# A change to a kernel

A Trainium2 kernel in raw Bass. Each change is traced through the code before it is run; then its result is given, and at the end why.

## The kernel

This version passes the check below. Parts that the changes do not touch are left out, as marked.

~~~python
from contextlib import ExitStack
import concourse.bass as bass
from concourse import mybir
F32 = mybir.dt.float32
BF16 = mybir.dt.bfloat16
I32 = mybir.dt.int32
ALU = mybir.AluOpType
ACT = mybir.ActivationFunctionType
X = mybir.AxisListType.X
ds = bass.ds
P = 128
NIMG = 8
SIDE = 16
TOK = SIDE * SIDE
NTOK = NIMG * TOK
NT = NTOK // P
D = 192
C = 96
WS = 14
WIN = WS * WS
NH = 12
HD = 16
# ... lines 23 to 29 left out
HALF = 64
# ... lines 31 to 35 left out
HT = HID // P
FREQ = SIDE * (SIDE // 2 + 1)
FT = FREQ // 2
NE = 8
NTILE = 39
CAP = NTOK + P
FREE = NE * CAP
GROUPS = NT // 4
DX = D + 4
XB = 4
W1W = HT * P + HT // 2 * P + HT
BIG = -1.0e30
DOWN, UP = 122144, 181376
# ... lines 49 to 51 left out
MAX_BANKS = (0, 1, 7)
SCORE_BANKS = (2, 3, 4)
LINKS = 31
EARLY = 9
# ... lines 56 to 58 left out
def metaformer(nc, a, out):
    with ExitStack() as ctx:
# ... lines 61 to 66 left out
        ps = ctx.enter_context(nc.psum_tensor("ps", [P, 8, 512], F32))
# ... lines 68 to 71 left out
        xs_d = dram("xs_d", (FREE + P, DX))
# ... lines 73 to 129 left out
        xs = over_ao("xs", [P, XB, DX])
        wst = over_ao("wst", [P, 2, W1W])
# ... lines 132 to 147 left out
        down = memory(DOWN, UP)
        xn = down("xn", [P, 4, D])
        xf = down("xf", [P, 4, 2 * FREQ])
        y1 = down("y1", [CPLX, 4, 2 * FREQ])
        y2 = down("y2", [FT, 2, 2, 4 * C])
        ht = down("ht", [P, HT, 512])
        xh = down("xh", [P, 2, 512])
        xh_at = DOWN + 4 * (4 * D + 2 * 4 * 2 * FREQ + 16 * C + HT * 512)
        over_xh = memory(xh_at, xh_at + 4 * 2 * 512)
        ht_end = memory(xh_at - 2 * 4 * 4 * DX, xh_at)
        ab2 = down("ab2", [FT, 4 * C])
        gate = down("gate", [C, 2, NE])
        tri = down("tri", [P, P])
        ones = down("ones", [P, P])
        rev = down("rev", [P, 4, NE])
        step128 = down("step128", [P, NE, 40])
        scan0 = down("scan0", [P, NE, 4])
        first_slot = down("first_slot", [P, NE])
        places = down("places", [P, NT])
        slot_i = [down(f"slot_i{k}", [P, 2, 4], I32) for k in range(GROUPS)]
        place_i = down("place_i", [P, 2], I32)
        st4 = down("st4", [P, 4, 6])
        mv4 = down("mv4", [P, 4, 2])
        rstd4 = down("rstd4", [P, 4])
        g = {n: down("g_" + n, [P, 4, NE]) for n in
             ("logit", "sub", "exp", "prob", "eq", "one1", "one2", "rest", "both", "tot", "cum", "slot", "t")}
# ... lines 174 to 180 stand in the diff
        tile_slot = down("tile_slot_i", [P, 40], I32)
        texp_i = down("texp_i", [P, 40], I32)
        adds = down("adds", [P, 40])
        add_base = down("add_base", [P, 40])
        add_wait = down("add_wait_i", [P, 40], I32)
        wrow = down("wrow", [P, 2])
# ... lines 187 to 193 stand in the diff
                 "n1 t1 xt1_ok q1_ps k1_ps v1_ps q1_ok k1_ok v1_ok k1_out0 k1_out1 q1_out kp_out "
                 "rel_ps relh_ok relw_ok rel_out0 rel_out1 low_ok k1_low q1_low c_low0 c_low1 "
                 "const_in lb0 lb1 lf0 lf1 v_pair "
                 "m_ps m_red m_turned m_row_ok m_in t_ps t_exp pv o_zero o_tr o_rec o_nrm o_ok o_out o_last0 o_last1 "
                 "ao_in p_ps res n4 t4 xt4_ok h_ps h_ok f_ps "
                 "a_x a_xf a_p1 a_y1 a_p2 a_y2 a_out moe_in xz "
                 "n_stat n_aggr n_var n_sd n_inv g_n g_t g_xt g_ps gchain g_exp g_both g_col g_rank g_run g_slot g_tab sc0 sc1 "
                 "tchain free_in res_out0 res_out1 "
                 "xs_in0 xs_in1 xs_in2 xs_in3 e_t e_xt e_wc e_h e_g e_y e_yb e_place e_wd e_w e_ys added0 added1")
        s = {n: sem(n) for n in names.split()}
        from_one = ("xt1_ok q1_ok k1_ok k1_low v1_ok t1 k1_out0 k1_out1 o_ok t_exp pv o_out res t4 f_ps "
                    "a_x a_y2 a_out e_ys").split()
# ... lines 206 to 212 left out
        def rel_copies(eng, copy, r):
            kind = r % 2
            out_ = rels[:, kind, :].rearrange("p (b t) -> p b t", b=NIMG)
            for j in range(4):
                eng.wait_ge(s["rel_ps"], 4 * r + j + 1)
                bank = ps[0:84, 4 * kind + j, :]
                if kind == 0:
                    rows = bank.rearrange("p (r x) -> p r x", r=4)
                    n = NIMG * WS
                    copy(out_[:, :, 4 * WS * j:4 * WS * (j + 1)].rearrange("p b (r w) -> p r b w", r=4),
                         rows[:, :, 0:n].rearrange("p r (b w) -> p r b w", b=NIMG), "relh_ok")
                    copy(out_[:, :, MAINC + 8 * j:MAINC + 8 * (j + 1)].rearrange("p b (r w) -> p r b w", r=4),
                         rows[:, :, n:P].rearrange("p r (b w) -> p r b w", b=NIMG), "relh_ok")
                else:
                    cols = bank.rearrange("p (r b h) -> p r b h", r=4, b=NIMG)
                    full = out_[:, :, 0:MAINC].rearrange("p b (h w) -> p w b h", w=WS)
                    if j < 3:
                        copy(full[:, 4 * j:4 * j + 4], cols, "relw_ok")
                    else:
                        copy(full[:, 12:14], cols[:, 0:2], "relw_ok")
                        copy(out_[:, :, MAINC:].rearrange("p b (h w) -> p w b h", w=2), cols[:, 2:4], "relw_ok")
        def low_rows(n):
            return (qb[:, n, :], qa[:, n, :]), (kb[:, n, :], ka[:, n, :])
        def key_cols(b):
            return PAD0 + b * KBLK
        def head(e):
# ... lines 239 to 244 stand in the diff
                sp.sem_inc(s[name], 1)
            def tokens(j):
                sp.dma_start(x[:, 4 * j:4 * j + 4, :], a["xp"].rearrange("t p d -> p t d")[:, 4 * j:4 * j + 4, :]
                             ).then_inc(s[f"x_in{j}"], 16)
            tokens(0)
            sp.dma_start(ident[:], a["ident"]).then_inc(s["ident_in"], 16)
            sp.dma_start(wqkv[0:C], a["wqkv"][0:C]).then_inc(s["w1_in"], 16)
            sp.dma_start(wqkv[C:C + 1], a["wqkv"][C:C + 1]).then_inc(s["w1_in"], 16)
            for j in range(1, 4):
# ... lines 254 to 261 left out
            sp.dma_start(xs_d[FREE:, :], a["free_rows"]).then_inc(s["free_in"], 16)
            with sp.Fori(0, NIMG // 2) as it:
                for u in range(2):
                    sp.wait_ge(s["k1_low"], 1 + 2 * it + u + 1)
                    for gq in range(2):
                        sp.dma_start(k_d[0][gq * C:(gq + 1) * C, ds(PAD0 + KBLK * u + it * (2 * KBLK), KBLK)],
                                     kst[:, u, gq, :]).then_inc(s[f"k1_out{u}"], 16)
                        sp.dma_start(k_d[1][gq * C:(gq + 1) * C, ds(PAD0 + KBLK * u + it * (2 * KBLK), KBLK)],
# ... lines 270 to 287 left out
            def load_pair(p, n, low, queries_keys=True, positions=True):
                Q, K = (qb, kb) if low else (qa, ka)
                for e in range(2):
                    r = e * HALF
                    sq = s[("lb" if low else "lf") + str(n)]
                    if queries_keys:
                        sp.dma_start(Q[r:r + HD, n, :], q_d[low][ds(HD * e + 2 * HD * p, HD), :]).then_inc(sq, 16)
                        sp.dma_start(K[r:r + HD, n, :], k_d[low][ds(HD * e + 2 * HD * p, HD), :]).then_inc(sq, 16)
                    if positions:
                        for kind in range(2):
                            sp.dma_start(Q[r + HD + WS * kind:r + HD + WS * (kind + 1), n, :],
                                         rel_d[low][kind][ds(WS * e + 2 * WS * p, WS), :]).then_inc(sq, 16)
# ... lines 300 to 317 left out
            for e in range(2):
                for kind in range(2):
                    first = e * HALF + HD + WS * kind
                    sp.dma_start(qb[first:first + WS, 0, :], lowr[WS * e:WS * e + WS, kind, :]
# ... lines 322 to 334 left out
            def store_outputs(p, to_dram):
                sp.wait_ge(s["o_ok"], 1 + 2 * p + 2)
                for par in range(2):
                    for e in range(2):
# ... lines 339 to 342 left out
                        else:
                            first = HD * e + 2 * HD * p - C
                            dst = ao[first:first + HD, 1, :]
# ... lines 346 to 368 left out
                                     ).then_inc(s[f"o_last{k}"], 16)
            sp.wait_ge(s["o_out"], 1 + 64 * (NPAIR - 1))
            for k in range(2):
                sp.wait_ge(s[f"o_last{k}"], 64)
            for dst, name in ((gate, "gate"), (tri, "tri"), (rev, "rev"), (step128, "step128"),
                              (scan0, "scan0"), (first_slot, "first_slot"), (places, "places"), (add_base, "add_base")):
                sp.dma_start(dst[:], a[name]).then_inc(s["moe_in"], 16)
            sp.dma_start(ab2[:], a["ab2"].broadcast_to([FT, 4 * C])).then_inc(s["moe_in"], 16)
            for e in range(NE):
# ... lines 378 to 383 stand in the diff
                sp.dma_start(out[4 * group:4 * group + 4].rearrange("t p d -> p t d"), x[:, 4 * group:4 * group + 4, :]
                             ).then_inc(s[f"res_out{group // 2}"], 16)
            def first_slot_of(j):
                return sp.value_load(tile_slot[0:1, ds(j, 1)], min_val=0, max_val=FREE)
            def load_rows(j, b, first=None):
# ... lines 389 to 397 stand in the diff
            sp.wait_ge(s["sc0"], 16 * NT)
            for j in range(XB):
                load_rows(j, j)
            store_residual(2)
            store_residual(3)
# ... lines 403 to 418 stand in the diff
            for j in range(EARLY + 1, 3 * XB):
                sp.wait_ge(s["e_ys"], 1 + j - XB + 1)
                load_rows(j, j % XB)
            rounds = NTILE // XB - 1
            with sp.Fori(2, rounds) as it:
                for u in range(XB):
                    sp.wait_ge(s["e_ys"], 1 + XB * it + u + 1)
                    load_rows(XB * it + XB + u, u)
            for j in range(XB * (rounds + 1), NTILE):
                sp.wait_ge(s["e_ys"], 1 + j - XB + 1)
                load_rows(j, j % XB)
        @block.gpsimd
        def _(pool):
# ... lines 432 to 448 left out
            def values(p, nbuf):
                for lo, hi, rows in ((0, 2 * NIMG, 98), (2 * NIMG, 3 * NIMG + 1, P)):
                    nc.gpsimd.tensor_copy(
                        vp[0:rows, nbuf, lo:hi, :, 0:HD],
                        v_all[0:rows, lo:hi, ds(p * 32, 32)].rearrange("p k (e d) -> p k e d", e=2)
# ... lines 454 to 479 left out
                for nbuf in range(2):
                    pool.wait_ge(s["pv"], 1 + 10 * it + 5 * nbuf + 5)
                    values(2 * it + 2 + nbuf, nbuf)
            for k in range(2):
                pool.wait_ge(s[f"o_last{k}"], 64)
            nc.gpsimd.memset(ones[:], 1.0).then_inc(s["xz"], 1)
            def scatter(group, tiles):
                for t in tiles:
                    for k in range(2):
# ... lines 489 to 494 stand in the diff
                scatter(group, range(4))
            pool.wait_ge(s["g_tab"], 3)
            pool.wait_ge(s["res_out0"], 48)
            acc = out.rearrange("t p d -> (t p) d")
            for j in range(NTILE):
                u = j % 2
                if j == EARLY:
                    pool.wait_ge(s["g_tab"], 6)
                    pool.wait_ge(s["res_out1"], 32)
                if j >= 2:
                    pool.wait_ge(s[f"added{u}"], 16 * (j // 2))
                if j >= 3:
                    first = pool.value_load(add_wait[0:1, j:j + 1], min_val=16, max_val=16 * NTILE)
                pool.wait_ge(s["e_ys"], 1 + j + 1)
                if j >= 3:
                    pool.wait_ge(s[f"added{1 - u}"], first)
                elif j:
                    pool.wait_ge(s[f"added{1 - u}"], 16)
                nc.gpsimd.indirect_dma_start(
                    acc, bass.IndirectOffsetOnAxis(ap=place_i[:, j % 2:j % 2 + 1], axis=0), ys[:, j % 2, :], None,
                    compute_op=ALU.add).then_inc(s[f"added{u}"], 16)
                if j == 2:
                    pool.wait_ge(s["g_slot"], 2 * GROUPS)
                    pool.wait_ge(s["g_col"], 4 * GROUPS)
                if j in (2, 3):
                    scatter(GROUPS - 1, (2 * j - 4, 2 * j - 3))
            for u in range(2):
                pool.wait_ge(s[f"added{u}"], 16 * ((NTILE + 1 - u) // 2))
        @block.scalar
        def _(act):
            def copy(dst, src, done):
                nc.scalar.activation(dst, src, ACT.Copy).then_inc(s[done], 1)
# ... lines 527 to 539 left out
            def turned_image(i, u):
                act.wait_ge(s["t1"], 1 + i + 1)
                copy(xt1[0:C, u, :, 0:TOK], ps[0:C, u, :].rearrange("p (c t) -> p c t", c=2), "xt1_ok")
            def queries(i, u, first):
                act.wait_ge(s["q1_ps"], i + 1)
                copy(qt[:, :, ds(first, TOK)], ps[0:C, 2, :].rearrange("p (g t) -> p g t", g=2), "q1_ok")
# ... lines 546 to 554 left out
            copy(*low[0], "c_low1")
            queries(NIMG - 2, 0, (NIMG - 2) * TOK)
            copy(*low[1], "c_low1")
# ... lines 558 to 560 left out
            rel_copies(act, copy, 1)
# ... lines 562 to 578 left out
            rel_copies(act, copy, 3)
# ... lines 580 to 584 left out
            def turned_tokens(group):
                act.wait_ge(s["t4"], 1 + group + 1)
                for c in range(2):
                    copy(xt[:, c, :], ps[:, c, :], "xt4_ok")
            def turned_hidden(group):
                act.wait_ge(s["t4"], 1 + group + 1)
                for c in range(2):
                    copy(xh[:, c, :], ps[:, c, :], "xt4_ok")
# ... lines 593 to 599 left out
            def spectrum(it, chunks=(0, 1)):
                for c in chunks:
                    for part in range(2):
                        act.wait_ge(s["a_x"], 1 + it * 4 + 2 * c + part + 1)
                        rows = slice(HALF * part, HALF * part + HALF)
                        for e in range(2):
                            copy(xf[rows, 2 * c + e, :], ps[HALF * e:HALF * e + HALF, 2 + 2 * c + part, 0:2 * FREQ], "a_xf")
# ... lines 607 to 614 left out
            def turned_rows(group, bank=0):
                act.wait_ge(s["g_t"], group + 1)
                for c in range(2):
                    copy(xtm[:, c, :], ps[0:C, bank + c, :], "g_xt")
# ... lines 619 to 621 left out
            def mixing(it):
# ... lines 623 to 625 left out
                turned_tokens(it + GROUPS)
# ... lines 627 to 637 left out
            for it in range(GROUPS - 1):
                gelus(it)
                turned_hidden(it + 1)
            gelus(GROUPS - 1)
# ... lines 642 to 644 left out
            act.wait_ge(s["ones_ok"], 2)
            turned_tokens(GROUPS)
            spectrum(0)
            rectified(0)
            with act.Fori(1, GROUPS - 1) as it:
                mixing(it)
            mixing(GROUPS - 1)
            def gelu(j, u):
                act.wait_ge(s["e_h"], j + 1)
# ... lines 654 to 681 stand in the diff
        def _(dve):
            def stats(t):
                nc.vector.bn_stats(stat[:, ds(t, 1), :], x[:, ds(t, 1), :]).then_inc(s["stat_ok"], 1)
            mvf = mv[:].rearrange("p t k -> p (t k)")
            def normal(dst, t):
                return nc.vector.tensor_scalar(dst, x[:, ds(t, 1), :], mvf[:, ds(t * 2, 1)], rstd[:, ds(t, 1)],
                                               ALU.subtract, ALU.mult)
            parts, aggrs = [0], [0]
            def variances(n, lo, hi, eps):
# ... lines 691 to 695 left out
                nc.vector.tensor_scalar(rstd[:, lo:hi], mv[:, lo:hi, 1], eps, None, ALU.add).then_inc(s["var_ok"], 1)
# ... lines 697 to 718 left out
            def keys_values(i, u, outs, t2):
# ... lines 720 to 726 left out
                nc.vector.tensor_copy(v_all[0:98, ds(t2, 2), :],
                                      ps[0:98, 5, 0:2 * D].rearrange("p (k d) -> p k d", k=2)).then_inc(s["v1_ok"], 1)
                dve.wait_ge(s["v1_ps"], t2 + 2)
                nc.vector.tensor_copy(v_all[:, ds(i + 2 * NIMG, 1), :], ps[:, 6:7, 0:D]).then_inc(s["v1_ok"], 1)
# ... lines 731 to 744 left out
            def copy(dst, src, done):
                nc.vector.tensor_copy(dst, src).then_inc(s[done], 1)
            def relative(r):
                if r % 2 == 0:
                    if r >= 2:
                        dve.wait_ge(s["rel_out0"], 32)
                    rel_copies(dve, copy, r)
# ... lines 752 to 756 left out
                copy(lowr[:, r % 2, :], rels[:, r % 2, :], "low_ok")
# ... lines 758 to 772 left out
            def sums_out(p, k, step):
# ... lines 774 to 780 left out
                elif step == 2:
                    dve.wait_ge(s["o_rec"], done + 1)
                    nc.vector.tensor_tensor(by_block(onr[:])[:, :, 0:HD], by_block(ott[:])[:, :, 0:HD],
                                            rinv[:].unsqueeze(2).broadcast_to([P, 16, HD]), ALU.mult
# ... lines 785 to 790 left out
            def pair(p, n):
                first = p == 0
                for mu in range(MAX_AHEAD, 20):
                    step = mu - MAX_AHEAD - INVERT_AT
                    if 0 <= step < 4 and not first:
# ... lines 796 to 817 left out
            def onto_residual(t, bank, made, group_tile=None):
                xi = x[:, ds(t, 2), :]
                nc.vector.tensor_tensor(xi, xi, ps[:, bank, 0:2 * D].rearrange("p (k d) -> p k d", k=2), ALU.add
# ... lines 821 to 824 left out
                for k in range(2):
                    if group_tile is None:
                        stats(t + k)
                    else:
                        nc.vector.bn_stats(st4[:, group_tile + k, :], x[:, ds(t + k, 1), :]).then_inc(s["n_stat"], 1)
# ... lines 830 to 854 left out
            with dve.Fori(0, GROUPS - 1) as it:
# ... lines 856 to 861 left out
            residual("f_ps", NT // 2, GROUPS - 1)
            variances(3, NT - 4, NT, 1e-6)
            inv_std(NT - 4, NT)
            def biases(it):
                for k in range(4):
                    dve.wait_ge(s["a_p2"], it * 4 + k + 1)
                    nc.vector.tensor_tensor(y2[:, k // 2, k % 2, :], ps[0:FT, 2 + k, 0:4 * C], ab2[:], ALU.add
                                            ).then_inc(s["a_y2"], 1)
# ... lines 870 to 875 left out
            def per8(v):
                return v.unsqueeze(2).broadcast_to([P, 4, NE])
# ... lines 878 to 881 left out
            def mixed(it):
# ... lines 883 to 890 left out
                nc.vector.tensor_scalar(rstd4[:], mv4[:, :, 1], 1e-5, None, ALU.add).then_inc(s["n_var"], 1)
            def token_rows(group):
# ... lines 893 to 895 left out
                for k in range(4):
                    nc.vector.tensor_scalar(rows[group][:, k:k + 1, 0:D], x[:, ds(group * 4 + k, 1), :], mv4[:, k, 0:1],
                                            rstd4[:, k:k + 1], ALU.subtract, ALU.mult).then_inc(s["g_n"], 1)
                nc.vector.tensor_copy(rows[group][:, :, D], places[:, ds(group * 4, 4)]).then_inc(s["g_col"], 1)
            def largest(group):
                chain[0] = 0
                dve.wait_ge(s["g_ps"], group + 1)
                link(group, nc.vector.tensor_copy(flat(g["logit"]), ps[:, gate_bank(group), 0:4 * NE]))
                link(group, red(v4["max"][:], g["logit"][:], X, ALU.max))
                link(group, tt(g["sub"][:], g["logit"][:], per8(v4["max"][:]), ALU.subtract))
            def chosen(group, it=None):
                dve.wait_ge(s["g_exp"], group + 1)
                link(group, red(v4["sum"][:], g["exp"][:], X, ALU.add))
# ... lines 909 to 919 left out
                link(group, nc.vector.scalar_tensor_tensor(g["rest"][:], g["one1"][:], -2.0, g["prob"][:],
                                                           ALU.mult, ALU.add))
                pick("rest", "m2", "k2", "one2")
                tt(g["both"][:], g["one1"][:], g["one2"][:], ALU.add).then_inc(s["g_both"], 1)
            def shares(group):
                link(group, tt(v4["den"][:], v4["m1"][:], v4["m2"][:], ALU.add))
                link(group, nc.vector.tensor_scalar(v4["den"][:], v4["den"][:], 1e-9, None, ALU.add))
                link(group, nc.vector.reciprocal(v4["rden"][:], v4["den"][:]))
                link(group, tt(v4["w1"][:], v4["m1"][:], v4["rden"][:], ALU.mult))
                link(group, tt(v4["w2"][:], v4["m2"][:], v4["rden"][:], ALU.mult))
                nc.vector.tensor_copy(rows[group][:, :, D + 1], v4["w2"][:]).then_inc(s["g_col"], 1)
                tt(rows[group][:, :, D + 2], v4["w1"][:], v4["w2"][:], ALU.subtract).then_inc(s["g_col"], 1)
                nc.vector.tensor_copy(rows[group][:, :, D + 3], v4["k1"][:]).then_inc(s["g_col"], 1)
# ... lines 933 to 946 stand in the diff
                    nc.vector.tensor_copy(slot_i[group][:, k, :], v4[f"s{k + 1}"][:]).then_inc(s["g_slot"], 1)
                tt(v8["next"][:], v8["next"][:], by_expert(g["cum"])[:, :, 3], ALU.add).then_inc(s["g_run"], 1)
            steps = [0]
            def step(ins):
                steps[0] += 1
                ins.then_inc(s["tchain"], 1)
                dve.wait_ge(s["tchain"], steps[0])
            def table(lo, n):
                step(tt(above[:], v8["cnt"][:].unsqueeze(2).broadcast_to([P, NE, 16]), step128[:, :, 0:16], ALU.is_gt))
                step(red(v8["full"][:], above[:], X, ALU.add))
                step(nc.vector.tensor_scalar(v8["padded"][:], v8["full"][:], float(P), None, ALU.mult))
                step(nc.vector.tensor_tensor_scan(v8["end"][:], ones[:, 0:NE], v8["padded"][:], 0.0, ALU.mult, ALU.add))
                ends = v8["end"][:].unsqueeze(1).broadcast_to([P, n, NE])
                step(tt(ended[:, lo:lo + n], ends, step128[:, :, 0:n].rearrange("p e j -> p j e"), ALU.is_le))
                step(red(tile["ended"][:, lo:lo + n], ended[:, lo:lo + n], X, ALU.add))
# ... lines 962 to 964 left out
            def first_slots(lo, n):
                hops = v8["hop"][:].unsqueeze(1).broadcast_to([P, n, NE])
                step(tt(ended[:, lo:lo + n], ended[:, lo:lo + n], hops, ALU.mult))
                step(red(tile["begin"][:, lo:lo + n], ended[:, lo:lo + n], X, ALU.add))
                step(tt(tile["slot"][:, lo:lo + n], tile["begin"][:, lo:lo + n], step128[:, 0, 0:n], ALU.add))
                step(nc.vector.tensor_scalar(tile["slot"][:, lo:lo + n], tile["slot"][:, lo:lo + n], v8["taken"][:, 0:1],
                                             float(FREE), ALU.add, ALU.min))
                nc.vector.tensor_copy(tile_slot[:, lo:lo + n], tile["slot"][:, lo:lo + n]).then_inc(s["g_tab"], 1)
            def additions(lo, n):
                step(nc.vector.tensor_scalar(tile["rev"][:, lo:lo + n], tile["expert"][:, lo:lo + n], -1.0, float(NE),
                                             ALU.mult, ALU.add))
# ... lines 976 to 979 left out
                step(nc.vector.scalar_tensor_tensor(adds[:, a0:hi], adds[:, a0:hi], 16.0, add_base[:, a0:hi],
                                                    ALU.mult, ALU.add))
                nc.vector.tensor_copy(add_wait[:, a0:hi], adds[:, a0:hi]).then_inc(s["g_tab"], 1)
            def early_table():
                dve.wait_ge(s["g_run"], 2)
                step(nc.vector.scalar_tensor_tensor(v8["cnt"][:], v8["next"][:], 1.0 - P, first_slot[:],
                                                    ALU.add, ALU.subtract))
                step(nc.vector.memset(v8["taken"][:], 0.0))
                step(nc.vector.memset(v8["hop"][:], float(CAP)))
                table(0, EARLY)
                step(tt(v8["hop"][:], v8["hop"][:], v8["padded"][:], ALU.subtract))
                first_slots(0, EARLY)
                additions(0, EARLY)
                step(tt(v8["begin"][:], v8["end"][:], v8["padded"][:], ALU.subtract))
                step(nc.vector.tensor_scalar(v8["begin"][:], v8["begin"][:], -1.0, float(EARLY * P), ALU.mult, ALU.add))
                step(nc.vector.scalar_tensor_tensor(v8["taken"][:], v8["begin"][:], 0.0, v8["padded"][:],
                                                    ALU.max, ALU.min))
                step(tt(v8["start"][:], first_slot[:], v8["taken"][:], ALU.add))
                step(nc.vector.memset(v8["hop"][:], float(CAP)))
                step(tt(v8["hop"][:], v8["hop"][:], v8["taken"][:], ALU.subtract))
                step(tt(v8["hop"][:, 0:NE - 1], v8["hop"][:, 0:NE - 1], v8["taken"][:, 1:NE], ALU.add))
            def late_table():
                step(tt(v8["cnt"][:], v8["next"][:], v8["start"][:], ALU.subtract))
                table(EARLY, NTILE - EARLY)
            def late_slots():
                step(tt(v8["hop"][:], v8["hop"][:], v8["padded"][:], ALU.subtract))
                first_slots(EARLY, NTILE - EARLY)
                additions(EARLY, NTILE - EARLY)
            def expert_of(j):
                return dve.value_load(texp_i[0:1, ds(j, 1)], min_val=0, max_val=NE - 1)
            def weights(j, u, gelus, e=None):
# ... lines 1011 to 1014 left out
                nc.vector.tensor_copy(wst[:, u, :], w1e[:, ds(e, 1), :].rearrange("p o w -> p (o w)")
                                      ).then_inc(s["e_wc"], 1)
            def result(j, b, u, adds, e=None):
# ... lines 1018 to 1020 left out
                nc.vector.tensor_tensor(yb[:], ps[:, 5, 0:D], b2e[:, ds(e, 1), :].rearrange("p o d -> p (o d)"),
                                        ALU.add).then_inc(s["e_yb"], 1)
# ... lines 1023 to 1025 left out
                nc.vector.scalar_tensor_tensor(wrow[:, 0:1], xs[:, b, D + 3:D + 4], tile["rev"][:, ds(j, 1)],
                                               xs[:, b, D + 2:D + 3], ALU.is_equal, ALU.mult).then_inc(s["e_wd"], 1)
                dve.wait_ge(s["e_wd"], j + 1)
                tt(wrow[:, 1:2], wrow[:, 0:1], xs[:, b, D + 1:D + 2], ALU.add).then_inc(s["e_w"], 1)
                dve.wait_ge(s["e_w"], j + 1)
                nc.vector.tensor_scalar(ys[:, u, :], yb[:], wrow[:, 1:2], None, ALU.mult).then_inc(s["e_ys"], 1)
            def mixing(it, more):
# ... lines 1033 to 1036 left out
                else:
                    dve.wait_ge(s["g_tab"], 1)
                    experts.extend(expert_of(j) for j in range(EARLY))
# ... lines 1040 to 1052 left out
            nc.vector.tensor_copy(v8["next"][:], first_slot[:])
# ... lines 1054 to 1058 left out
            for it in range(1, GROUPS - 1):
                mixing(it, True)
            mixing(GROUPS - 1, False)
            def early_weights(j):
                weights(j, j % 2, HT * (j - 1), experts[j])
            def early_result(j):
                result(j, j % XB, j % 2, 16 * (j // 2) if j >= 2 else None, experts[j])
            last = GROUPS - 1
            token_rows(last)
            early_weights(2)
            early_result(0)
            largest(last)
            early_weights(3)
            chosen(last)
# ... lines 1073 to 1080 stand in the diff
            assert chain[0] == LINKS
            early_result(3)
            early_weights(6)
            dve.wait_ge(s["g_run"], GROUPS)
            late_table()
            early_result(4)
            early_weights(7)
            late_slots()
            early_result(5)
            early_weights(8)
            dve.wait_ge(s["g_tab"], 4)
            early_result(6)
            weights(EARLY, EARLY % 2, HT * (EARLY - 1))
            early_result(7)
            with dve.Fori(2, NTILE // XB) as it:
                for u in range(XB):
                    weights(XB * it + u + 2, u % 2, HT * (XB * it + u + 1))
                    result(XB * it + u, u, u % 2, (16 * XB // 2) * it + 16 * (u // 2))
            for j in range(XB * (NTILE // XB), NTILE):
                if j + 2 < NTILE:
                    weights(j + 2, j % 2, HT * (j + 1))
                result(j, j % XB, j % 2, 16 * (j // 2))
        @block.tensor
        def _(pe):
            mm = nc.tensor.matmul
            def two(dst, lhs, rhs):
                mm(dst, lhs(0)[0:C], rhs(0)[0:C], start=True, stop=False)
                return mm(dst, lhs(1), rhs(1), start=False, stop=True)
            pe.wait_ge(s["ident_in"], 16)
            pe.wait_ge(s["zero_ok"], 4)
            def turn_image(i, u, first=False):
                pe.wait_ge(s["n1"], 2 * i + 2)
                if not first:
# ... lines 1114 to 1138 left out
            turn_image(0, 0, first=True)
# ... lines 1140 to 1158 left out
            def relative(r):
                gq, kind = r // 2, r % 2
                qi = qt[:, gq, :].rearrange("p (b t) -> p b t", b=NIMG)
                for j in range(4):
                    bank = 4 * kind + j
                    if r >= 2:
                        rel_done(pe, r - 2)
                    for q in range(4):
                        i = 4 * j + q
                        table = (relw if kind else relh)[:, i % WS, :]
                        dst = ps[0:84, bank, q * P:(q + 1) * P]
                        if kind == 0:
                            mm(dst[:, 0:NIMG * WS], table, qi[:, :, WS * i:WS * i + WS], start=True, stop=True)
                            last = mm(dst[:, NIMG * WS:P], table, qi[:, :, MAINC + 2 * i:MAINC + 2 * i + 2],
                                      start=True, stop=True)
                        elif i < WS:
                            last = mm(dst, table, qi[:, :, i:MAINC:WS], start=True, stop=True)
                        else:
                            last = mm(dst, table, qi[:, :, MAINC + i - WS:TOK:2], start=True, stop=True)
# ... lines 1178 to 1180 left out
            def max_unit(p, n, mu):
                bank = MAX_BANKS[mu % 3]
# ... lines 1183 to 1188 left out
                if mu < 16:
                    e, b = mu % 2, mu // 2
                    for q in range(2):
                        last = mm(ps[0:98, bank, q * WIN:(q + 1) * WIN],
                                  qb[head(e), n, b * TOK + 98 * q:b * TOK + 98 * q + 98],
                                  kb[head(e), n, key_cols(b):key_cols(b) + WIN], start=True, stop=True)
                else:
                    e, hb = mu % 2, (mu - 16) // 2
                    for k in range(4):
# ... lines 1198 to 1201 left out
                        mm(ps[r, bank, q * 256:q * 256 + P], lhs, kb[head(e), n, 0:P], start=True, stop=True)
                        last = mm(ps[r, bank, q * 256 + P:q * 256 + 256], lhs,
# ... lines 1204 to 1212 left out
            def score_units(p, n, j):
                pe.wait_ge(s["t_exp"], 1 + 20 * p + (2 * j - 1 if j else 0))
                banks = [SCORE_BANKS[(2 * j + e) % 3] for e in range(2)]
                if j == 0:
                    for e in range(2):
                        mm(ps[:, banks[e], 0:NIMG * EDGE], ka[head(e), n, 0:PAD0],
                           qa[head(e), n, :].rearrange("p (b t) -> p b t", b=NIMG)[:, :, WIN:], start=True, stop=True
                           ).then_inc(s["t_ps"], 1)
                elif j == 1:
                    for b in range(NIMG):
                        for e in range(2):
                            last = mm(ps[:, banks[e], b * EDGE:(b + 1) * EDGE],
# ... lines 1225 to 1228 left out
                else:
                    b = j - 2
                    for k in range(2):
                        for e in range(2):
                            last = mm(ps[0:98, banks[e], k * WIN:(k + 1) * WIN],
# ... lines 1234 to 1237 left out
            def product(p, n, w):
                pe.wait_ge(s["t_exp"], 1 + 20 * p + 4 * w + 4)
                if w == 0:
                    def edge(k, par):
                        return ps[:, 5 + k, :].rearrange("p (q t) -> p q t", q=2)[:, :, WIN:]
                    for k in range(2):
                        for par in range(2):
                            for e in range(2):
                                r = HALF * par + 32 * e
                                pr = pte[:, e, 0, :].rearrange("p (b t) -> p b t", b=NIMG)
                                mm(edge(k, par)[r:r + 32], vp[:, n, 3 * NIMG, e, :],
                                   pr[:, 4 * k + par:4 * k + par + 3:2, :], start=True, stop=False)
                        for q in range(2):
                            for par in range(2):
                                for e in range(2):
                                    r = HALF * par + 32 * e
                                    b = 4 * k + 2 * q + par
                                    last = mm(edge(k, par)[r:r + 32, q, :], vp[:, n, 2 * NIMG + b, e, :],
                                              pte[:, e, 1, b * EDGE:(b + 1) * EDGE], start=False, stop=(q == 1))
                else:
                    for kt in range(2):
                        for par in range(2):
                            for e in range(2):
# ... lines 1261 to 1263 left out
                                last = mm(ps[r:r + 32, 5 + k, q * TOK:q * TOK + WIN], vp[0:98, n, 2 * b + kt, e, :],
                                          pt[:, (2 * b + e) % 8, kt * WIN:(kt + 1) * WIN], start=(kt == 0), stop=(kt == 1))
                last.then_inc(s["pv"], 1)
            def pair(p, n):
                first = p == 0
                for j in range(10):
# ... lines 1270 to 1277 left out
                    if j == 0:
                        if not first:
# ... lines 1280 to 1306 left out
            def project(i, bank):
                for k in range(2):
                    last = two(ps[:, bank, k * D:(k + 1) * D], lambda c: ao[:, c, ds(i * TOK + k * P, P)],
# ... lines 1310 to 1335 left out
            def hidden_layer(it):
                pe.wait_ge(s["xt4_ok"], it * 2 + 2)
                for i in range(HT // 2):
# ... lines 1339 to 1341 left out
                    for q in range(2):
                        m = 2 * i + q
                        mm(ps[:, banks[q], :], win[:, m * P:(m + 1) * P], xh[:, 1 - q, :], start=True, stop=False)
                    for q in range(2):
                        half = (HT + i) * P
                        r = slice(64 * q, 64 * q + 64)
                        last = mm(ps[:, banks[q], :], win[r, half:half + P], xh[r, q, :], start=False, stop=True)
                    last.then_inc(s["h_ps"], 1)
                pe.wait_ge(s["res"], 1 + NT // 2 + it * 2)
            def output_layer(it, half):
                for k in (2 * half, 2 * half + 1):
                    for m in range(HT):
                        if k == 0:
                            pe.wait_ge(s["h_ok"], it * HT + m + 1)
                        last = mm(ps[:, 6 + half, (k % 2) * D:(k % 2 + 1) * D], ht[:, m, k * P:(k + 1) * P],
# ... lines 1357 to 1361 left out
            for it in range(GROUPS - 1):
                hidden_layer(it)
                output_layer(it, 0)
                tokens_normal(it + 1)
                turn_hidden(xn)
                output_layer(it, 1)
            hidden_layer(GROUPS - 1)
            output_layer(GROUPS - 1, 0)
            tokens_normal(GROUPS)
            turn_blocks()
            output_layer(GROUPS - 1, 1)
            def forward(it):
# ... lines 1374 to 1379 stand in the diff
                                last = mm(ps[:, 2 + 2 * c + part, i * FREQ:(i + 1) * FREQ], pair,
                                          dft[:, q, part * FREQ:(part + 1) * FREQ], start=(q == 0), stop=(q == 1))
                        last.then_inc(s["a_x"], 1)
            def mix(k):
                for c in range(2):
                    mm(ps[:, 6 + k // 2, (k % 2) * D:(k % 2 + 1) * D], xt[:, c, k * P:(k + 1) * P], wb[:, c, :],
                       start=(c == 0), stop=False)
            def first_layer(it, c):
                pe.wait_ge(s["a_xf"], it * 8 + 4 * c + 4)
                for n in (2 * c, 2 * c + 1):
                    mm(ps[0:CPLX, 2 + n, 0:2 * FREQ], aw1[:, n, :], xf[:, n, :], start=True, stop=True
                       ).then_inc(s["a_p1"], 1)
            def second_layer(it):
                pe.wait_ge(s["xt4_ok"], 2 * GROUPS + it * 2 + 2)
# ... lines 1394 to 1397 left out
                for k in range(4):
                    i, f = k // 2, k % 2
                    first = i * FREQ + f * FT
                    for n in range(4):
                        last = mm(ps[0:FT, 2 + k, n * C:(n + 1) * C], y1[:, n, first:first + FT], aw2[:, n, :],
                                  start=True, stop=True)
                    last.then_inc(s["a_p2"], 1)
            def inverse(it, i):
                for k in (2 * i, 2 * i + 1):
                    q = k % 2
                    if q == 0:
                        pe.wait_ge(s["a_y2"], 1 + it * 4 + 2 * i + 2)
                    else:
                        mix(k)
                    for f in range(2):
                        for r in range(2):
                            last = mm(ps[:, 6 + i, q * D:(q + 1) * D], idft[:, f, r, q * P:(q + 1) * P],
# ... lines 1415 to 1418 left out
            def turn_rows(group):
                pe.wait_ge(s["g_n"], 4 * group + 4)
                for c in range(2):
                    for k in range(4):
                        last = nc.tensor.transpose(ps[0:C, gate_bank(group) + c, k * P:(k + 1) * P],
                                                   rows[group][:, k, c * C:(c + 1) * C], ident[:])
                last.then_inc(s["g_t"], 1)
            def gates(group):
                pe.wait_ge(s["g_xt"], 2 * group + 2)
                for k in range(4):
                    for c in range(2):
                        last = mm(ps[:, gate_bank(group), k * NE:(k + 1) * NE], xtm[:, c, k * P:(k + 1) * P], gate[:, c, :],
                                  start=(c == 0), stop=(c == 1))
                last.then_inc(s["g_ps"], 1)
# ... lines 1433 to 1439 stand in the diff
                forward(it)
                first_layer(it, 0)
                pe.wait_ge(s["xt4_ok"], 2 * GROUPS + it * 2 + 2)
                turn_rows(it - 1)
                first_layer(it, 1)
# ... lines 1445 to 1454 stand in the diff
                inverse(it, 1)
            def turn_x(j, u, loaded):
                pe.wait_ge(s[f"xs_in{u}"], loaded)
                pe.wait_ge(s["e_xt"], j)
                for c in range(2):
                    last = nc.tensor.transpose(ps[:, 0, c * P:(c + 1) * P], xs[:, u, 64 * c:64 * c + P], ident[:])
                last.then_inc(s["e_t"], 1)
            pe.wait_ge(s["h_ok"], GROUPS * HT)
            pe.wait_ge(s["moe_in"], 16 * 9)
# ... lines 1464 to 1469 left out
            tokens_normal(GROUPS + 1)
            turn_blocks()
            inverse(0, 1)
            for it in range(1, GROUPS - 1):
                mixing(it, True)
            mixing(GROUPS - 1, False)
            pe.wait_ge(s["w3_in"], 16 * (2 * NE + 1))
            pe.wait_ge(s["g_slot"], 2 * (GROUPS - 1))
            def first(j, u, gelus):
                pe.wait_ge(s["e_wc"], j + 1)
                pe.wait_ge(s["e_xt"], j + 1)
                if gelus is not None:
                    pe.wait_ge(s["e_g"], gelus)
# ... lines 1483 to 1494 stand in the diff
                e = pe.value_load(texp_i[0:1, ds(j, 1)], min_val=0, max_val=NE - 1)
                pe.wait_ge(s["e_g"], HT * (j + 1))
                pe.wait_ge(s["e_ys"], 1 + j)
                for k in range(HT):
# ... lines 1499 to 1511 stand in the diff
                    pe.wait_ge(s["g_tab"], 4)
                if j >= 1:
                    second(j - 1, (j - 1) % 2)
            with pe.Fori(2, (NTILE - 3) // XB) as it:
                for u in range(XB):
                    j = XB * it + u + 2
                    first(j, u % 2, HT * (XB * it + u + 1))
                    turn_x(XB * it + u + 3, (u + 3) % XB, it * 16 + 16 * (1 + (u + 3) // XB))
                    second(XB * it + u + 1, (u + 1) % 2)
            first(NTILE - 1, (NTILE - 1) % 2, HT * (NTILE - 2))
            second(NTILE - 2, (NTILE - 2) % 2)
            second(NTILE - 1, (NTILE - 1) % 2)
def constants():
# ... lines 1525 to 1561 left out
    free_rows = np.zeros((P, DX), np.float32)
    free_rows[:, D] = NTOK + np.arange(P)
    return {
# ... lines 1565 to 1569 left out
        "rev": np.broadcast_to(np.arange(NE, 0, -1, dtype=np.float32), (P, 4, NE)),
        "step128": np.broadcast_to(P * j, (P, NE, 40)),
        "first_slot": np.broadcast_to(CAP * np.arange(NE, dtype=np.float32), (P, NE)),
        "scan0": scan0,
        "places": np.arange(NTOK, dtype=np.float32).reshape(NT, P).T,
        "free_rows": free_rows,
        "add_base": np.broadcast_to(16 * ((np.maximum(j, 1) - 1) // 2), (P, 40)),
# ... lines 1577 to 1589 left out
def packed(w, b):
# ... lines 1591 to 1593 left out
    half = [np.concatenate([cols[:64, m], cols[P:, m + 1]]) for m in range(0, HT, 2)]
    return np.concatenate(full + half + [b.reshape(HT, P).T], 1)
# ... lines 1596 to 1602 left out
def layout(v):
# ... lines 1604 to 1615 left out
    for n in range(4):
        first = HALF * (n % 2)
        arr["wb"][first:first + BLK, n // 2] = v["L1_conv_Wb"].T[n * BLK:(n + 1) * BLK]
# ... lines 1619 to 1626 left out
    for n in range(4):
        for part in range(2):
            first = HALF * part
            arr["aw1"][first:first + BLK, n, 0:BLK] = w1[n, :, :, part]
            arr["aw1"][first:first + BLK, n, HALF:CPLX] = w1[n, :, :, 1 - part]
            arr["aw2"][first:first + BLK, n, 0:BLK] = w2[n, :, :, part]
            arr["aw2"][first:first + BLK, n, BLK:C] = w2[n, :, :, 1 - part]
            arr["ab1"][first:first + BLK, n] = b1[n, :, part]
# ... lines 1635 to 1654 left out
~~~

## The check

Each version is built for the chip and then run in the instruction-level simulator with its race detector on. The run must end, and the outputs must be finite and agree with the reference within bounds. A version can fail by a data race, a semaphore race, a deadlock, NaN or inf, wrong values, a read of memory that it has not written, or a refusal by the build. The simulator fills memory that was never written with NaN and refuses most reads of bytes that still belong to an earlier tile.

## Change 1, to the kernel above

~~~diff
--- before.py
+++ after.py
@@ -174,7 +174,6 @@
         v4 = {n: down("v_" + n, [P, 4]) for n in ("max", "sum", "rsum", "m1", "k1", "m2", "k2", "den", "rden",
                                                   "w1", "w2", "s1", "s2")}
         v8 = {n: down("e_" + n, [P, NE]) for n in ("next", "cnt", "full", "padded", "end", "begin", "taken", "start", "hop")}
-        next_i = down("next_i", [P, NE], I32)
         above = down("above", [P, NE, 16])
         ended = down("ended", [P, 40, NE])
         tile = {n: down("tile_" + n, [P, 40]) for n in ("ended", "begin", "inside", "slot", "expert", "rev")}
@@ -187,7 +186,7 @@
         rows3 = down("rows3", [P, 4, DX])
         carry4 = down("carry4", [1, 1])
         xtm = down("xtm", [C, 2, 512])
-        xst = down("xst", [P, 2, P])
+        xst = down("xst", [P, 2, 2, P])
         rows = [over_xh("rows0", [P, 4, DX])] + [ht_end(f"rows{k}", [P, 4, DX]) for k in (1, 2)] + [rows3]
         names = ("spare_ok x_in0 x_in1 x_in2 x_in3 ident_in rel_in w1_in w2_in w3_in "
                  "stat_ok aggr_ok var_ok sd_ok rstd_ok ones_ok zero_ok "
@@ -239,6 +238,8 @@
             return slice(e * HALF, e * HALF + AUG)
         def gate_bank(group):
             return 6 if group == GROUPS - 1 else 0
+        def rank_bank(group):
+            return 7 if group == GROUPS - 1 else 5
         @block.sync
         def _(sp):
             for name in from_one:
@@ -378,6 +379,9 @@
                 sp.dma_start(w1e[:, e, :], a["w1e"][:, e, :]).then_inc(s["w3_in"], 16)
                 sp.dma_start(w2e[:, e, :, :], a["w2e"][:, e, :, :]).then_inc(s["w3_in"], 16)
             sp.dma_start(b2e[:].rearrange("p e d -> p (e d)"), a["b2e"].broadcast_to([P, NE * D])).then_inc(s["w3_in"], 16)
+            for e in range(NE):
+                sp.dma_start(xs_d[e * CAP:(e + 1) * CAP, :].rearrange("(t p) d -> t p d", p=P),
+                             a["free_rows"].unsqueeze(0).broadcast_to([CAP // P, P, DX])).then_inc(s["free_in"], 16)
             sp.dma_start(out[NT], a["free_rows"][:, 0:D]).then_inc(s["res_out0"], 16)
             def store_residual(group):
                 sp.wait_ge(s["res"], 1 + NT + 2 * group + 2)
@@ -389,9 +393,6 @@
                 if first is None:
                     first = first_slot_of(j)
                 sp.dma_start(xs[:, b, :], xs_d[ds(first, P), :]).then_inc(s[f"xs_in{b}"], 16)
-            def free_rows(e):
-                first = sp.value_load(next_i[0:1, e:e + 1], min_val=0, max_val=FREE - P)
-                sp.dma_start(xs_d[ds(first, P), :], a["free_rows"]).then_inc(s["free_in"], 16)
             store_residual(0)
             store_residual(1)
             sp.wait_ge(s["g_tab"], 2)
@@ -403,16 +404,8 @@
             for j in range(XB, EARLY):
                 sp.wait_ge(s["e_ys"], 1 + j - XB + 1)
                 load_rows(j, j % XB)
-                if j == EARLY - 3:
-                    sp.wait_ge(s["g_run"], GROUPS + 1)
-                    for e in range(NE // 2):
-                        free_rows(e)
-                if j == EARLY - 2:
-                    for e in range(NE // 2, NE):
-                        free_rows(e)
             sp.wait_ge(s["g_tab"], 5)
             first = first_slot_of(EARLY)
-            sp.wait_ge(s["free_in"], 16 * (NE + 1))
             sp.wait_ge(s["sc1"], 16 * NT)
             sp.wait_ge(s["e_ys"], 1 + EARLY - XB + 1)
             load_rows(EARLY, EARLY % XB, first)
@@ -489,6 +482,7 @@
                         nc.gpsimd.indirect_dma_start(
                             xs_d[:, :], bass.IndirectOffsetOnAxis(ap=slot_i[group][:, k, t:t + 1], axis=0),
                             rows[group][:, t, :], None).then_inc(s[f"sc{group // 2}"], 16)
+            pool.wait_ge(s["free_in"], 16 * (NE + 1))
             for group in range(GROUPS - 1):
                 pool.wait_ge(s["g_slot"], 2 * group + 2)
                 pool.wait_ge(s["g_col"], 4 * group + 4)
@@ -654,28 +648,28 @@
                 for m in range(HT):
                     nc.scalar.activation(hts[:, u, m, :], ps[:, 1 + 2 * u + m % 2, m // 2 * P:(m // 2 + 1) * P],
                                          ACT.Gelu, bias=wst[:, u, W1W - HT + m:W1W - HT + m + 1]).then_inc(s["e_g"], 1)
-            def turned(j):
+            def turned(j, u):
                 act.wait_ge(s["e_t"], j + 1)
-                copy(xst[:], ps[:, 0, 0:2 * P].rearrange("p (c t) -> p c t", c=2), "e_xt")
-            turned(0)
+                copy(xst[:, u], ps[:, 0, 0:2 * P].rearrange("p (c t) -> p c t", c=2), "e_xt")
+            turned(0, 0)
+            turned(1, 1)
             root(GROUPS - 1)
             prepare(ACT.Gelu)
-            turned(1)
             gelu(0, 0)
             turned_rows(GROUPS - 1, gate_bank(GROUPS - 1))
-            turned(2)
+            turned(2, 0)
             gelu(1, 1)
             prepare(ACT.Exp)
             exponentials(GROUPS - 1)
             prepare(ACT.Gelu)
             for j in range(3, EARLY + 1):
-                turned(j)
+                turned(j, j % 2)
                 gelu(j - 1, (j - 1) % 2)
             with act.Fori(2, (NTILE - 3) // XB) as it:
                 for u in range(XB):
-                    turned(XB * it + u + 2)
+                    turned(XB * it + u + 2, u % 2)
                     gelu(XB * it + u + 1, (u + 1) % 2)
-            turned(NTILE - 1)
+            turned(NTILE - 1, (NTILE - 1) % 2)
             gelu(NTILE - 2, (NTILE - 2) % 2)
             gelu(NTILE - 1, (NTILE - 1) % 2)
         @block.vector
@@ -933,14 +927,14 @@
             def slots(group):
                 dve.wait_ge(s["g_rank"], 2 * group + 2)
                 link(group, nc.vector.tensor_copy(by_expert(g["tot"]),
-                                                  ps[:, gate_bank(group) + 1, 4 * NE:8 * NE].rearrange("p (t e) -> p e t", e=NE)))
+                                                  ps[:, rank_bank(group), 4 * NE:8 * NE].rearrange("p (t e) -> p e t", e=NE)))
                 link(group, nc.vector.tensor_tensor_scan(flat(g["cum"]), scan0[:].rearrange("p e t -> p (e t)"),
                                                          flat(g["tot"]), 0.0, ALU.mult, ALU.add))
                 link(group, tt(flat(g["t"]), flat(g["cum"]), flat(g["tot"]), ALU.subtract))
                 link(group, tt(g["slot"][:], by_expert(g["t"]).rearrange("p e t -> p t e"),
                                v8["next"][:].unsqueeze(1).broadcast_to([P, 4, NE]), ALU.add))
                 link(group, tt(g["slot"][:], g["slot"][:],
-                               ps[:, gate_bank(group) + 1, 0:4 * NE].rearrange("p (t e) -> p t e", e=NE), ALU.add))
+                               ps[:, rank_bank(group), 0:4 * NE].rearrange("p (t e) -> p t e", e=NE), ALU.add))
                 for k, one in enumerate(("one1", "one2")):
                     link(group, tt(g["t"][:], g["slot"][:], g[one][:], ALU.mult))
                     link(group, red(v4[f"s{k + 1}"][:], g["t"][:], X, ALU.add))
@@ -1073,8 +1067,6 @@
             early_result(1)
             early_weights(4)
             slots(last)
-            dve.wait_ge(s["g_run"], GROUPS)
-            nc.vector.tensor_copy(next_i[:], v8["next"][:]).then_inc(s["g_run"], 1)
             early_result(2)
             early_weights(5)
             shares(last)
@@ -1374,6 +1366,8 @@
                 pe.wait_ge(s["a_y2"], 1 + it * 4)
                 for c in range(2):
                     for part in range(2):
+                        if it and c and part:
+                            pe.wait_ge(s["g_slot"], 2 * it)
                         for i in range(2):
                             for q in range(2):
                                 pair = xnp[:, 2 * i + q, 2 * c:2 * c + 2, :].rearrange("p n d -> p (n d)")
@@ -1433,7 +1427,7 @@
             def ranks(group):
                 pe.wait_ge(s["g_both"], group + 1)
                 both = g["both"][:].rearrange("p t e -> p (t e)")
-                bank = gate_bank(group) + 1
+                bank = rank_bank(group)
                 mm(ps[:, bank, 0:4 * NE], tri[:], both, start=True, stop=True).then_inc(s["g_rank"], 1)
                 mm(ps[:, bank, 4 * NE:8 * NE], ones[:], both, start=True, stop=True).then_inc(s["g_rank"], 1)
             def mixing(it, more):
@@ -1445,10 +1439,10 @@
                 gates(it - 1)
                 second_layer(it)
                 inverse(it, 0)
+                pe.wait_ge(s["a_y2"], 1 + it * 4 + 4)
                 ranks(it - 1)
                 if more:
                     tokens_normal(GROUPS + 1 + it)
-                    pe.wait_ge(s["g_slot"], 2 * it)
                     turn_blocks()
                 else:
                     turn_x(0, 0, 16)
@@ -1483,12 +1477,12 @@
                 def hidden(m):
                     return ps[:, 1 + 2 * u + m % 2, m // 2 * P:(m // 2 + 1) * P]
                 for m in range(HT):
-                    mm(hidden(m), wst[:, u, m * P:(m + 1) * P], xst[:, 1 - m % 2, :], start=(m < 2), stop=False,
+                    mm(hidden(m), wst[:, u, m * P:(m + 1) * P], xst[:, u, 1 - m % 2, :], start=(m < 2), stop=False,
                        skip_group_check=True)
                 for m in range(HT):
                     r = slice(64 * (m % 2), 64 * (m % 2) + 64)
                     half = (HT + m // 2) * P
-                    last = mm(hidden(m), wst[r, u, half:half + P], xst[r, m % 2, :], start=False, stop=True,
+                    last = mm(hidden(m), wst[r, u, half:half + P], xst[r, u, m % 2, :], start=False, stop=True,
                               skip_group_check=True)
                 last.then_inc(s["e_h"], 1)
             def second(j, u):
@@ -1499,13 +1493,15 @@
                     last = mm(ps[:, 5, 0:D], hts[:, u, k, :], w2e[:, ds(e, 1), k, :], start=(k == 0), stop=(k == HT - 1))
                 last.then_inc(s["e_y"], 1)
             last = GROUPS - 1
+            turn_x(1, 1, 16)
             for j in range(EARLY + 1):
                 if j == 2:
                     gates(last)
                 first(j, j % 2, HT * (j - 1) if j >= 2 else None)
                 if j == 1:
                     turn_rows(last)
-                turn_x(j + 1, (j + 1) % XB, 16 * ((j + 1) // XB + 1))
+                if j:
+                    turn_x(j + 1, (j + 1) % XB, 16 * ((j + 1) // XB + 1))
                 if j == 3:
                     ranks(last)
                 if j == EARLY:
~~~

### Trace

1. Hunks in order.
 - `next_i` is removed.
 - `xst` grows from `[P, 2, P]` to `[P, 2, 2, P]`.
 - `rank_bank(group)` is new: 7 for the last group, 5 otherwise (it was 1 for the others).
 - SP gains eight DRAM to DRAM fills of `xs_d` with `free_rows`, on `free_in`.
 - SP loses the `free_rows(e)` helper, its calls, a `g_run` wait and its `free_in` wait.
 - Pool gains `free_in` >= 16 * 9 before scattering.
 - ScalarE `turned` takes a slot `u`, and `turned(1, 1)` moves earlier.
 - DVE `slots` reads `rank_bank`; the `next_i` copy and its `g_run` wait go.
 - PE `forward` gains a `g_slot` wait.
 - `ranks` writes `rank_bank`.
 - PE `mixing` gains an `a_y2` wait and loses its `g_slot` wait.
 - `first` reads `xst[:, u]`.
 - `turn_x(1, 1, 16)` moves before the tile loop.

2. Space. The `down` region runs from 122144 to 181376, 59232 bytes. HID is not printed; HT = 6 is taken as the likely value (HID = 4 * D = 768).
 - xn 3072, xf 4608, y1 4608, y2 6144, ht 12288, xh 4096: 34816.
 - ab2 1536, gate 64, tri and ones 1024, rev 128, step128 1280, scan0 128, first_slot 32, places 64, slot_i 128, place_i 8, st4 96, mv4 32, rstd4 16: 39352.
 - g 13 * 128 = 1664, v4 13 * 16 = 208, v8 288: 41512.
 - above 512, ended 1280, tile 960, five 160-byte tables 800, wrow 8: 45072.
 - rows3 3136, carry4 4, xtm 4096, xst 2048: 54356.
 That leaves more than 4,000 bytes, so the extra 992 bytes fit.

3. The fills. CAP = 2048 + 128 = 2176 and CAP // P = 17, so the destination view is [17, 128, 196] and the source is `free_rows` broadcast to the same shape. A DMA source may repeat, and each destination element is named once. By the Trainium skill's page on DMA, the engine count follows the slowest dimension, and 17 has no divisor up to 16 except 1, so such a pattern may use a single engine. If one descriptor moves one row, that is 17 * 128 = 2176 on that engine, below 65,535. Slow, but legal.

4. Is each fill ordered before the scatters and the loads? `free_in` receives 16 from the FREE rows and 8 * 16 from the fills, 144 in all, and Pool waits `16 * (NE + 1)` = 144. This is the full total, so no partial completion can satisfy it. SP's first `load_rows` waits `sc0` >= 16 * NT = 256: groups 0 and 1, four tiles, two choices, 16 DMAs of 16. Those were issued by Pool after its `free_in` wait, so the loads follow the fills through `sc0`. The SP wait that was removed is covered.

5. Removed DVE wait `g_run` >= GROUPS. The next printed user of `next` is `late_table`, and `dve.wait_ge(s["g_run"], GROUPS)` still stands in front of it. The old GROUPS + 1 value had only the deleted SP wait as a printed consumer. `chain[0] == LINKS` does not count the deleted copy.

6. The two `xst` slots. Could `turned(2, 0)` overwrite slot 0 while `first(0)` reads it? ScalarE runs `gelu(0, 0)` first, which waits `e_h` >= 1, set by the last matmul of `first(0)`. `turned(3, 1)` likewise follows `gelu(1, 1)`. In the Fori, XB = 4 is even, so `u % 2` equals the tile parity on every trip, and the last tile, 38, uses slot 0 on both engines. For bank 0, `turn_x(1, 1, 16)` waits `e_xt` >= 1, so tile 0 has been copied out before tile 1 is transposed. Tile 0's turn stays inside `mixing(last, False)`, and the `if j:` guard prevents a second turn of tile 1. The counts match.

7. Bank 5 as the rank bank, write side. For `it` = 1, 2, 3, `ranks(it - 1)` writes bank 5. `second_layer(it)` writes bank 2 + k with k = 3 there, and `biases` reads it. The added `pe.wait_ge(s["a_y2"], 1 + it * 4 + 4)` demands all four bias reads of this trip; at it = 1 that is 9, and 1 + 4 + 4 increments give 9. Might DVE be held before its fourth bias? `biases` loops all four k, its `a_p2` increments come from the already issued `second_layer`, and `inverse(it, 0)` already needed the second of them. This wait can be met.

8. Bank 5, reuse side. `forward(it)` writes `ps[:, 2 + 2 * c + part]`, so c = 1, part = 1 is bank 5. The new guard is
 `if it and c and part: pe.wait_ge(s["g_slot"], 2 * it)`.
 Which rank result sits in bank 5 when `forward(it)` starts? The previous trip's, `ranks(it - 2)`. Its slots increments bring `g_slot` to 2 * (it - 1). The guard asks for two more. Who supplies them? `slots(group)` increments `g_slot` once per k, two per group, and `g_slot` is not in `from_one`, so it starts at 0.

9. Hand run at it = 1, on PE. `mixing(1, True)` begins with `forward(1)`. `a_y2` >= 5 is met by trip 0's biases. Parts (0,0), (0,1) and (1,0) issue. At (1,1) the queue stops for `g_slot` >= 2. Value 2 needs both increments of `slots(0)`. `slots(0)` opens with `dve.wait_ge(s["g_rank"], 2)`. The printed increments of `g_rank` are in `ranks`, called as `ranks(it - 1)` late in `mixing(1)`, after `gates(0)`, `second_layer(1)` and `inverse(1, 0)`, and as `ranks(last)` in the tile loop.

10. Could hidden lines call `ranks(0)` earlier? It waits `g_both` >= 1, which `chosen(0)` raises after `g_exp`, downstream of `largest(0)`'s `g_ps` wait. `g_ps` comes from `gates(0)`, fed by `turn_rows(0)`; both stand in `mixing(1)` behind `forward(1)`. An early call would block as well. The old code held the wait for 2 * it after `ranks(it - 1)` in the same trip, where that value was right. Carried forward into `forward(it)` unchanged, it names a group not yet ranked.

11. Remaining engines at that point. Pool waits `g_slot` >= 2 for group 0. SP waits in `store_residual(1)` for the residual of trip 1. ScalarE waits for the rest of `a_x` in trip 1: part (1,1) never issues. DVE cannot reach `slots(0)` completion. Nothing outside the cycle increments `g_slot`.

12. Weighing. Space, fills, free-row ordering, `xst` slots and the bank 5 write side close. The guard in `forward` forms a cycle on every schedule: PE needs `g_slot` 2, DVE needs `g_rank` 2, and `g_rank` needs PE past the guard. It is met at it = 1, before any scatter or expert tile runs. The forecast is a deadlock.

Verdict before the run: it deadlocks (chance of passing: 3 in 100).

### Result

The version deadlocked.

~~~text
DeadlockException: Deadlock detected!
simulate(): machine quiescent with 40 timeline(s) still parked — deadlock:
  core 0 I-2086: parked on SemWait { wait: SyncWait { sync_type: semaphore, id: 171, ant_name: Some("a_x"), wait_mode: sem_ge_reg, wait_value: None, wait_reg: Some("Activation_tmp_2083") }, receive_overhead_ns: 8 }
  core 0 I-3244: parked on SemWait { wait: SyncWait { sync_type: semaphore, id: 171, ant_name: Some("a_x"), wait_mode: sem_ge_imm, wait_value: Some(9), wait_reg: None }, receive_overhead_ns: 7 }
[cut]
~~~

## Why change 1 failed

Another version passed the same check. Against the failing version:

~~~diff
--- before.py
+++ after.py
@@ -1366,8 +1366,8 @@
                 pe.wait_ge(s["a_y2"], 1 + it * 4)
                 for c in range(2):
                     for part in range(2):
-                        if it and c and part:
-                            pe.wait_ge(s["g_slot"], 2 * it)
+                        if it > 1 and c and part:
+                            pe.wait_ge(s["g_slot"], 2 * (it - 1))
                         for i in range(2):
                             for q in range(2):
                                 pair = xnp[:, 2 * i + q, 2 * c:2 * c + 2, :].rearrange("p n d -> p (n d)")
~~~

The fault is the guard added to `forward`: `if it and c and part: pe.wait_ge(s["g_slot"], 2 * it)`. On the tensor queue `mixing(1, True)` starts with `forward(1)`, and its last part (c = 1, part = 1) asks for `g_slot` >= 2. Only `slots(0)` can supply that, one increment per k, and it first waits for `g_rank` >= 2. Those two increments come from `ranks(0)`, which stands later in the same `mixing(1)`, after `forward(1)`. Each side waits for the other.

The message agrees. `a_x` starts at 1, trip 0 adds 4 and trip 1 only 3, so it stays at 8. The fourth part of trip 1 is awaited as 1 + 4 + 2 + 1 + 1 = 9, the printed immediate. The register wait is ScalarE's, likely the same value inside its `Fori`; the engine of the immediate wait is not printed.

The repair asks for `2 * (it - 1)` and only when `it > 1`: 2 at it = 2, 4 at it = 3. That covers `slots(it - 2)`, the last reader of bank 5 before `forward(it)` overwrites it; at it = 1 no ranks are in that bank yet. It cures the cycle and keeps the needed order. The rule, read from the code, is that a queue cannot pass a wait whose increments depend on its own later instructions. A chip has the same in-order waits and would hang (not run).

The trace in hindsight. The forecast was right, by the true cause. Steps 8 to 10 decided it: the guard asks for two increments more than `ranks(it - 2)` can lead to, and `ranks(0)` lies behind it. Step 11's "part (1,1) never issues" matches `a_x` short of 9. Step 2 rests on a guessed HT = 6, since HID is not printed. The failing run ended in trip 1, so it settles nothing about the order of the fills before the scatters, the `xst` slots or the expert tiles. The passing version differs only in the guard, so those stand in a version that passed the simulator.

To carry over. When a semaphore wait is moved from after its producer call to an earlier place in a loop body, recount its value for the trip in which it now stands, and check at the first guarded trip that the increments do not depend on instructions later in the same queue.
